# A change to a kernel

A Trainium2 kernel in raw Bass. Each change is traced through the code before it is run; then its result is given, and at the end why.

## The inputs

The reference program's inputs, by name, type and shape:

~~~text
x: float32 [64, 32, 256]
itok_B_0_7: int32 [64]
fside_8xS_0: float32 [8, 32]
itok_B_0_15: int32 [64]
L0_cond_weights: float32 [8, 32, 32]
L0_ffn_U: float32 [8, 256, 64]
L0_ffn_V: float32 [8, 64, 256]
L0_ffn_W1: float32 [256, 256]
L0_ffn_b1: float32 [256]
L0_ffn_W2: float32 [256, 8]
L0_ffn_b2: float32 [8]
L1_cond_W: float32 [16, 256, 256]
L1_cond_b: float32 [16, 256]
L1_ffn_gate_w: float32 [64, 256]
L1_ffn_w_gate: float32 [64, 176, 256]
L1_ffn_w_up: float32 [64, 176, 256]
L1_ffn_w_down: float32 [64, 256, 176]
L1_ffn_sh_gate: float32 [352, 256]
L1_ffn_sh_up: float32 [352, 256]
L1_ffn_sh_down: float32 [256, 352]
~~~

## The kernel

This version passes the check below. Parts that the changes do not touch are left out, as marked.

~~~python
from contextlib import ExitStack
import concourse.bass as bass
from concourse import mybir
F32 = mybir.dt.float32
BF16 = mybir.dt.bfloat16
I32 = mybir.dt.int32
U32 = mybir.dt.uint32
ALU = mybir.AluOpType
ACT = mybir.ActivationFunctionType
AX = mybir.AxisListType
P = 128
B, S, D = 64, 32, 256
N = B * S
NS0, NS1 = 8, 16
K0, R0 = 8, 64
E, TOPK, F, FS = 64, 6, 176, 352
CAP = 2 * ((N * TOPK + E - 1) // E)
DC = D // P
G = 4
GT = N // G
TG = GT // P
TT = N // P
BG = B // G
BT = P // S
KR = K0 * R0
KC = KR // P
TJ = CAP // P
H = P // 2
SPACED = CAP + H
SLOTS = E * SPACED
RW = 272
TOK, WGT, EID = D, D + 1, D + 1 + TOPK
QP = 32
K3 = 3 * QP
SR = 8
UN = 8
FR, FT = P, F - P
CU = 64
WROW = DC * (FR + CU + FT + FR) + D
SCH = [(0, P), (P, P), (2 * P, FS - 2 * P)]
UE = 4
NW = 16
UL = 8
E1 = E + UL
WIDTHS4 = [160, 216, 280, CAP]
WIDTHS5 = [144, 184, 248, 312, CAP]
USED, UNUSED, LANDED = range(3)
READ = 4
assert TJ * P == CAP and G * GT == N
def program(nc, x, xT, idq0, idb0, idb1, w0, fs0, W1, b1, W2, b2, VT, UT, cW, cb, gT, wblk, wdt, sgu, sd, out):
    ctx = ExitStack()
    with ctx:
        def sb(name, shape, dt=F32):
            return ctx.enter_context(nc.sbuf_tensor(name, shape, dt))
        def sem(name):
            return ctx.enter_context(nc.semaphore(name))
        slots_d = nc.dram_tensor("slot_rows", [E1 * SPACED, RW], F32).ap()
        acc = [nc.dram_tensor(f"acc{j}", [N, D], F32).ap() for j in range(2)]
        ident = sb("ident", [P, P])
        identb = sb("identb", [P, P], BF16)
        tri = sb("tri", [P, P], BF16)
        onesb = sb("onesb", [P, P], BF16)
        sel = sb("sel", [3 * K0, KR], BF16)
        iota64 = sb("iota64", [P, E])
        e_off = sb("e_off", [P, E1])
        pcol = sb("pcol", [P, 1])
        iota_i = sb("iota_i", [P, E], I32)
        e_off_i = sb("e_off_i", [P, E1], I32)
        pcol_i = sb("pcol_i", [P, 1], I32)
        tokid = sb("tokid", [P, TT], I32)
        zrow = sb("zrow", [P, D])
        blank = sb("blank", [H, RW])
        i_q0 = sb("i_q0", [P, TT], I32)
        f_q0 = sb("f_q0", [P, TT])
        i_b0 = sb("i_b0", [K3, B], I32)
        i_b1 = sb("i_b1", [K3, B], I32)
        f_b0 = sb("f_b0", [K3, B])
        f_b1 = sb("f_b1", [K3, B])
# ... lines 79 to 125 left out
        OH = sb("OH", [P, TOPK, TG * E])
        M = sb("M", [P, TG * E], BF16)
        mc = sb("mc", [P, TG + 1, E], BF16)
        sa = sb("sa", [P, TG * E])
        sc = sb("sc", [P, TG * E])
        slf = sb("slf", [P, TOPK, TG])
        sli = sb("sli", [P, 2, TOPK, TG], I32)
        sil = sb("sil", [P, len(SCH), GT])
        hs = sb("hs", [P, len(SCH), GT])
        wall = hs[:, 0, 0:NS0 * S].rearrange("p (n s) -> p n s", s=S)
        gath0 = sil[:, 0, 0:TT * S].rearrange("p (t s) -> p t s", s=S)
        wb2 = sb("wb2", [P, 2, WROW])
        wt4 = sb("wt4", [P, UE, D])
        wt_more = sb("wt_more", [P, 3, D])
        facts = sb("facts", [P, 3, E1], I32)
        unused = sb("unused", [P, E1])
        tiles_f = sb("tiles_f", [P, E])
        seen = sb("seen", [P, E])
        fl = sb("fl", [P, E])
        onesf = sb("onesf", [P, E])
        last_wait = sb("last_wait", [P, 2], I32)
        sids = sb("sids", [P, SR, TJ], I32)
        wcol = sb("wcol", [P, SR, TJ])
        wk = sb("wk", [P, TJ, TOPK])
        cw_flat = cw[:, :, :, :].rearrange("p s k n -> p (s k n)")
        xg = cw_flat[:, 0:UE * TJ * RW].rearrange("p (u j d) -> p u j d", j=TJ, d=RW)
        xgT2 = sb("xgT2", [P, 2, DC, CAP])
        xgT = [xgT2[:, 0, :, :], xgT2[:, 1, :, :]] + [t[:, 0:DC * CAP].rearrange("p (k n) -> p k n", n=CAP) for t in (
            x_g[:, :, :].rearrange("p t d -> p (t d)"), xT_g[:, :, :].rearrange("p k n -> p (k n)"))]
        sg = sb("sg", [P, 2, CAP])
        ones_and_sums = xgT2[:, :, :, :].rearrange("p a k n -> p (a k n)").bitcast(BF16)
        OHb = ones_and_sums[:, 0:TOPK * TG * E].rearrange("p (k n) -> p k n", n=TG * E)
        OHt = ones_and_sums[:, TOPK * TG * E:(TOPK + 3) * TG * E].rearrange("p (k n) -> p k n", n=TG * E)
        hh = sb("hh", [P, 2, 2, CAP])
        yo = [t[:, b * TJ * D:(b + 1) * TJ * D].rearrange("p (j d) -> p j d", d=D)
              for t in (sil[:, :, :].rearrange("p c n -> p (c n)"), OH[:, :, :].rearrange("p k n -> p (k n)")) for b in range(2)]
        yin = [cw_flat[:, h * TT * D:(h + 1) * TT * D].rearrange("p (t d) -> p t d", d=D) for h in (1, 0)]
        assert UE * TJ * RW <= TT * D
# ... lines 164 to 167 left out
        wt_later = [W1s[:, 0, :], W1s[:, 1, :]] + [t[:, :, :].rearrange("p t e -> p (t e)") for t in (Ls, Lm)] + [sa[:, :], sc[:, :], wt_more[:, 0, :], wt_more[:, 1, :]]
        wt_later += [past_rows[:, 4 * WROW + i * D:4 * WROW + (i + 1) * D] for i in range(3)] + [wt_more[:, 2, :]]
        wt = [wt4[:, i, :] for i in range(UE)] + wt_later
        bank = [ctx.enter_context(nc.psum_tensor(f"bank{i}", [P, 512], F32)) for i in range(8)]
        bankb = bank[1][:, :].bitcast(BF16)
        COND = [6, 7, 2, 3]
        GUB = [0, 2, 4]
        SDB = [(7, 6), (7, 0)]
        def gcol(b, k, lo, n):
            o = k * (FR + CU + FT + FR) + lo
            return wb[b][:, o:o + n]
        def g_first(b, k): return gcol(b, k, 0, FR)
        def rest(b, k): return gcol(b, k, FR, CU + FT)
        def u_first(b, k): return gcol(b, k, FR + CU + FT, FR)
        def down_first(b): return wb[b][:, WROW - D:WROW]
        s_tick = sem("tick")
        s_const = sem("consts_made")
# ... lines 185 to 194 left out
        s_hp = sem("hidden_in_psum")
# ... lines 196 to 214 left out
        s_cp = sem("cond_rows_in_psum")
# ... lines 216 to 227 left out
        s_pair = sem("slots_ready")
# ... lines 229 to 235 left out
        s_flags = sem("flags_ready")
# ... lines 237 to 241 left out
        s_xg = [sem(f"expert_rows_loaded{i}") for i in range(UE)]
# ... lines 243 to 254 left out
        s_wz2 = sem("later_short_weights_padded")
        s_fin = sem("output_ready")
        s_out = sem("output_stored")
        def by_pieces(eng, used, work, done):
            with eng.If(used > P):
                work(0, P)
                with eng.If(used > P + H):
                    work(1, P)
                    with eng.If(used > 2 * P):
                        with eng.If(used > 2 * P + H):
                            work(2, P)
                        with eng.Else():
                            work(2, H)
                    with eng.Else():
                        eng.sem_inc(done or s_tick, 16)
                with eng.Else():
                    work(1, H)
                    eng.sem_inc(done or s_tick, 16)
            with eng.Else():
                with eng.If(used > H):
                    work(0, P)
                with eng.Else():
                    work(0, H)
                eng.sem_inc(done or s_tick, 32)
        def notes(eng):
            known = {}
            def get(what, e, u):
                lead = u % READ
                if (what, u - lead) not in known:
                    for old in [k for k in known if k[0] == what and k[1] < u - 3 * READ]:
                        del known[old]
                    known[what, u - lead] = nc.values_load_multi_w_load_instructions(
                        facts[0:1, what, bass.ds(e - lead, READ)], engines=[eng.engine],
                        skip_runtime_bounds_check_because="a count of rows clamped to 1 to CAP, or a row number clamped to the table by the minimum with CAP")[1]
                return known[what, u - lead][lead]
            return get
        def all_steps(step):
            for e in range(E):
                step(e, e, first=e == 0)
        def in_rounds(eng, step):
            with eng.Fori(0, E // UL) as i:
                for u in range(UL):
                    step(i * UL + u, u)
        def weights(eng, e, b):
            eng.dma_start(wb[b], wblk[bass.ds(e, 1), :, :].rearrange("a p n -> p (a n)")).then_inc(s_wb[b], 16)
            eng.dma_start(wt[b][0:FT], wdt[bass.ds(e, 1), :, :].rearrange("a p n -> p (a n)")).then_inc(s_wb[b], 16)
        block = ctx.enter_context(nc.Block())
        LAND0 = 6
        @block.sync
        def _(sp):
            sp.sem_inc(s_xp, 2 * UE)
            sp.sem_inc(s_ids2, 2 * UE)
            sp.dma_start(i_q0[:, :], idq0).then_inc(s_ids, 16)
            sp.dma_start(i_b0[:, :], idb0.to_broadcast([K3, B])).then_inc(s_ids, 16)
# ... lines 309 to 322 left out
            def cond_weights(g, t):
                for q in range(BT):
                    m = t * BT + q
                    which = sp.value_load(i_b1[0:1, g * BG + m:g * BG + m + 1], min_val=0, max_val=NS1 - 1)
                    sp.dma_start(cw[:, m, :, :], cW[bass.ds(which, 1), :, :].rearrange("a (k p) n -> p (a k) n", p=P)).then_inc(s_cw[t], 16)
            sp.wait_ge(s_ids, 48)
            for t in range(TG):
# ... lines 330 to 333 left out
            for g in range(G - 1):
                sp.wait_ge(s_mix, 2 * g + 2)
                sp.dma_start(x_g[:, :, :], x[(g + 1) * GT:(g + 2) * GT, :].rearrange("(t p) d -> p t d", p=P)).then_inc(s_x, 16)
                sp.wait_ge(s_x1, 2 * g + 2)
                sp.dma_start(xT_g[:, :, :], xT[:, (g + 1) * GT:(g + 2) * GT].rearrange("(k p) n -> p k n", p=P)).then_inc(s_xT, 16)
                for t in range(TG):
                    sp.wait_ge(s_cp, TG * g + t + 1)
                    cond_weights(g + 1, t)
            sp.wait_ge(s_wz, 1)
            weights(sp, 0, 0)
            weights(sp, 1, 1)
            sp.wait_ge(s_up, DC * G)
            weights(sp, 2, 2)
            weights(sp, 3, 3)
            sp.wait_ge(s_const, 3)
            sp.wait_ge(s_flags, 2)
            get = notes(sp)
            def fill(e, u):
                sp.dma_start(slots_d[bass.ds(get(UNUSED, e, u), H), :], blank[:, :]).then_inc(s_unused[u % UN], 16)
            for e in range(UL):
                fill(e, e)
            sp.wait_ge(s_wz2, 1)
            sp.wait_ge(s_mix, DC * G)
            sp.wait_ge(s_cp, TG * G)
            sp.wait_ge(s_x1p, 2 * G)
            for e in range(UE, NW):
                weights(sp, e, e)
            for g in range(G):
                sp.wait_ge(s_scat[g], 16 * TOPK * TG)
            def loads(e, u):
                def load(j, rows):
                    sp.dma_start(xg[0:rows, u % UE, j, :], slots_d[bass.ds(e * SPACED + j * P, rows), :]).then_inc(s_xg[u % UE], 16)
                used = get(USED, e, u)
                sp.wait_ge(s_unused[u % UN], (16 // UN) * (e - u % UN + UN))
                sp.sem_inc(s_tick, 1)
                by_pieces(sp, used, load, s_xg[u % UE])
            def step(e, u):
                sp.wait_ge(s_xp, 2 * e + 2)
                sp.wait_ge(s_ids2, 2 * e + 2)
                sp.sem_inc(s_tick, 1)
                loads(e, u)
                fill(e + UL, u + UL)
            in_rounds(sp, step)
            for j in range(2):
                sp.wait_ge(s_land, LAND0 + E + 1 + j)
# ... lines 379 to 386 left out
        def _(pool):
# ... lines 388 to 404 left out
            pool.affine_select(out=selv, in_=selv, compare_op=ALU.is_ge, fill=0.0, base=0,
                               pattern=[[-3, K0], [0, R0]], channel_multiplier=1)
            pool.iota(blank[:, TOK:TOK + 1].bitcast(I32), [[0, 1]], base=N, channel_multiplier=1).then_inc(s_const, 1)
            pool.wait_ge(s_const, 3)
            pool.affine_select(out=selv, in_=selv, compare_op=ALU.is_ge, fill=0.0, base=2,
# ... lines 410 to 415 left out
            pool.wait_ge(s_x1, 2)
            pool.wait_ge(s_const, 5)
            for j in range(2):
                pool.dma_start(acc[j].rearrange("(p r) d -> p r d", p=P),
                               zrow[:, :].unsqueeze(1).to_broadcast([P, N // P, D])).then_inc(s_acc[j], 16)
            for g in range(G):
                pool.wait_ge(s_pair, 2 * (g + 1))
                for t in range(TG):
                    for k in range(TOPK):
                        pool.indirect_dma_start(slots_d, bass.IndirectOffsetOnAxis(sli[:, g % 2, k, t:t + 1], 0),
                                                ctok[:, g % 2, t, :], None, bounds_check=SLOTS - 1, oob_is_err=False)\
                            .then_inc(s_scat[g], 16)
            pool.wait_ge(s_flags, 3)
            get = notes(pool)
            def scatters(e, u):
                def scatter(j, rows):
                    if j == 1:
                        pool.wait_ge(s_ys, 2 * e + 3)
                        pool.sem_inc(s_tick, 1)
                    if j == 2:
                        pool.wait_ge(s_yv, e + 2)
                        pool.sem_inc(s_tick, 1)
                    pool.indirect_dma_start(acc[u % 2], bass.IndirectOffsetOnAxis(sids[0:rows, u % SR, j:j + 1], 0),
                                            yo[u % UE][0:rows, j, :], None, bounds_check=N - 1, oob_is_err=False, compute_op=ALU.add).then_inc(s_acc[u % 2], 16)
                used, landed = get(USED, e, u), pool.value_load(facts[0:1, LANDED, bass.ds(e, 1)], min_val=16, max_val=16 * (TJ * E + TJ))
                pool.wait_ge(s_acc[u % 2], landed)
                pool.sem_inc(s_land, 1)
                pool.wait_ge(s_ys, 2 * e + 2)
                pool.sem_inc(s_tick, 1)
                by_pieces(pool, used, scatter, None)
            def step(e, u):
                scatters(e, u)
# ... lines 448 to 453 left out
        def _(act):
            act.sem_inc(s_ys, 1)
            def mixed(g):
                act.wait_ge(s_mix, 2 * g + 1)
                act.activation(h0T[:, 0, :], bank[0][:, :], ACT.Copy).then_inc(s_h0, 1)
            def base_rows(g):
                for h in range(2):
                    act.wait_ge(s_x1p, 2 * g + h + 1)
                    act.activation(base[:, g * TG + 2 * h:g * TG + 2 * h + 2, :],
                                   bank[4 + h][:, :].rearrange("p (t d) -> p t d", d=D), ACT.Copy).then_inc(s_base, 1)
            def hidden(g):
                for c in range(DC):
                    act.wait_ge(s_hp, 2 * g + 1 + c)
                    act.activation(hT[:, c, :], bank[2 + c][:, :], ACT.Relu, bias=b1s[:, c:c + 1]).then_inc(s_h, 1)
            def group(g):
# ... lines 469 to 477 left out
                if g >= 2:
                    act.wait_ge(s_scat[g - 2], 16 * TOPK * TG)
                for t in (0, 2):
                    act.wait_ge(s_cp, TG * g + t + 1)
                    act.activation(ctok[:, g % 2, t, 0:D], bank[COND[t]][:, 0:D], ACT.Copy).then_inc(s_cta, 1)
                act.wait_ge(s_cTp, 2 * g + 1)
# ... lines 484 to 492 left out
            def tokens(e, u):
                act.wait_ge(s_xp, 2 * (e + UE) + 1)
                act.activation(xgT[u % UE][:, 0, :], bank[0][:, 0:CAP], ACT.Copy).then_inc(s_xs, 1)
            mixed(0)
            hidden(0)
            for g in range(G):
                group(g)
            for g in range(G):
                for c, (lo, n) in enumerate(SCH):
                    if g == G - 1 and c == 2:
                        tokens(0, 0)
                    act.wait_ge(s_sh, len(SCH) * g + c + 1)
                    if g:
                        act.wait_ge(s_hs, len(SCH) * (g - 1) + c + 1)
                    act.activation(sil[0:n, c, :], bank[GUB[c]][0:n, :], ACT.Silu).then_inc(s_sil, 1)
                    if g == 0 and c == 1:
                        base_rows(G - 1)
            def step(e, u, first=False):
                if not first:
                    act.wait_ge(s_hh, 2 * e)
                act.wait_ge(s_gu, 3 * e + 1)
                act.activation(sg[:, 0, :], bank[2][:, 0:CAP], ACT.Silu).then_inc(s_sg, 1)
                act.wait_ge(s_gu, 3 * e + 2)
                act.activation(sg[0:FT, 1, :], bank[4][0:FT, 0:CAP], ACT.Silu).then_inc(s_sg, 1)
                if not first:
                    rows_out(e - 1, u - 1)
                if not (isinstance(e, int) and e >= E - 2):
                    tokens(e + 2, u + 2)
                if not first and e - 1 < E - NW:
                    weights(act, e - 1 + NW, (u - 1) % NW)
            def rows_out(e, u):
                act.wait_ge(s_ids2, 2 * (e + UE) + 2)
                act.wait_ge(s_land, LAND0 + e - 1)
                for j in range(2):
                    act.wait_ge(s_dp, 2 * e + 1 + j)
                    act.activation(yo[u % UE][:, j, :], bank[5 + j][:, 0:D], ACT.Copy, scale=wcol[:, u % SR, j:j + 1]).then_inc(s_ys, 1)
            tokens(1, 1)
            all_steps(step)
            rows_out(E - 1, E - 1)
        @block.vector
        def _(dve):
            v = nc.vector
            links = [0]
            def link(ins):
                links[0] += 1
                ins.then_inc(s_v, 1)
                dve.wait_ge(s_v, links[0])
            def mixed(g):
                dve.wait_ge(s_mix, 2 * g + 2)
                v.tensor_copy(h0T[:, 1, :], bank[1][:, :]).then_inc(s_h0, 1)
            dve.sem_inc(s_yv, 1)
            v.memset(mc[:, :, :], 0.0)
            v.memset(unused[:, :], 0.0)
            v.memset(ctok[:, :, :, EID + TOPK:RW], 0.0)
            v.memset(gath0[:, :, :], 0.0)
            v.memset(fs3[:, :], 0.0)
# ... lines 549 to 565 left out
            def mixing(lo, hi):
                for n in range(NS0):
                    link(v.copy_predicated(gath0[:, lo:hi, :], maskq[:, n, lo:hi].unsqueeze(2).to_broadcast([P, hi - lo, S]),
                                           wall[:, n, :].unsqueeze(1).to_broadcast([P, hi - lo, S])))
                for q in range(BT):
                    last = v.tensor_copy(bd[q * S:(q + 1) * S, lo:hi, q * S:(q + 1) * S], gath0[q * S:(q + 1) * S, lo:hi, :])
                last.then_inc(s_dve0, 1)
            def biases(lo, hi):
                v.tensor_tensor(bias0[:, lo:hi, :], f_b0[:, lo:hi].unsqueeze(2).to_broadcast([K3, hi - lo, S]),
                                fs3[:, :].unsqueeze(1).to_broadcast([K3, hi - lo, S]), ALU.mult).then_inc(s_bias0, 1)
            dve.wait_ge(s_wall, 16 * (BT + 1))
            mixing(0, TG)
# ... lines 578 to 586 left out
            def cond_bias():
                dve.wait_ge(s_w, 16 * 8)
                link(v.tensor_copy(cb3[0:NS1, :], cbs[:, :]))
                link(v.tensor_tensor(cbr[:, :], cbs[:, :], cb3[0:NS1, :], ALU.subtract))
                link(v.tensor_copy(cb3[QP:QP + NS1, :], cbr[:, :]))
                link(v.tensor_copy(cbs[:, :], cb3[QP:QP + NS1, :]))
                link(v.tensor_tensor(cbr[:, :], cbr[:, :], cbs[:, :], ALU.subtract))
                v.tensor_copy(cb3[2 * QP:2 * QP + NS1, :], cbr[:, :]).then_inc(s_cb3, 1)
            def shared_hidden(g, c):
                n = SCH[c][1]
                dve.wait_ge(s_sil, len(SCH) * g + c + 1)
                v.tensor_tensor(hs[0:n, c, :], sil[0:n, c, :], bank[GUB[c] + 1][0:n, :], ALU.mult).then_inc(s_hs, 1)
            def shared_add(g, halves=range(2)):
                for h in halves:
                    dve.wait_ge(s_sdp, 2 * g + h + 1)
                    rows2 = base[:, g * TG + 2 * h:g * TG + 2 * h + 2, :]
                    v.tensor_tensor(rows2, rows2, bank[SDB[g == G - 1][h]][:, :].rearrange("p (t d) -> p t d", d=D), ALU.add).then_inc(s_sb, 1)
            def slots_begun():
                link(v.tensor_tensor(sc[:, :], sc[:, :], sa[:, :], ALU.add))
                link(v.tensor_tensor(OH[:, :, :], OHb[:, :, :], sc[:, :].unsqueeze(1).to_broadcast([P, TOPK, TG * E]), ALU.mult))
            def slots_summed(g):
                link(v.reduce_sum(slf[:, :, :], OH[:, :, :].rearrange("p k (t e) -> p k t e", e=E), AX.X))
                v.tensor_copy(sli[:, g % 2, :, :], slf[:, :, :]).then_inc(s_pair, 1)
            def choice_weights(g):
                dve.wait_ge(s_m8e, 2 * g + 2)
                link(v.reduce_sum(zs[:, :], Lm[:, :, :], AX.X))
                link(v.reciprocal(zs[:, :], zs[:, :]))
                link(v.tensor_tensor(v8m[:, :, :], v8m[:, :, :], zs[:, :].unsqueeze(2).to_broadcast([P, TG, 8]), ALU.mult))
                link(v.reduce_sum(s6[:, :], v8m[:, :, 0:TOPK], AX.X))
                link(v.tensor_scalar(s6[:, :], s6[:, :], 1e-20, None, ALU.add))
                link(v.reciprocal(s6[:, :], s6[:, :]))
                v.tensor_copy(ctok[:, g % 2, :, EID:EID + TOPK], i8f[:, :, 0:TOPK])
                v.tensor_tensor(ctok[:, g % 2, :, WGT:WGT + TOPK], v8m[:, :, 0:TOPK],
                                s6[:, :].unsqueeze(2).to_broadcast([P, TG, TOPK]), ALU.mult).then_inc(s_pair, 1)
            def group(g):
                last_group = g == G - 1
# ... lines 623 to 641 left out
                for c in range(KC):
                    if g and c == 2:
                        slots_summed(g - 1)
                    elif c == 2:
                        v.tensor_scalar(ohb[:, :, :], f_b1[:, :].unsqueeze(2).to_broadcast([K3, B, S]), pm[:, 0:1], None, ALU.is_equal).then_inc(s_cb3, 1)
                    dve.wait_ge(s_vx, KC * g + c + 1)
                    dve.wait_ge(s_spr, KC * g + c + 1)
                    v.tensor_tensor(z[:, c, :], spread[:, c % 2, :], bank[4 + c][:, :], ALU.mult).then_inc(s_z, 1)
                if g == 0:
                    biases(BG, B)
                dve.wait_ge(s_xT, 16 * g + 16)
                for c in range(DC):
                    dve.wait_ge(s_up, DC * g + c + 1)
                    v.tensor_tensor(x1T[:, c, :], xT_g[:, c, :], bank[c][:, :], ALU.add).then_inc(s_x1, 1)
                if g >= 2:
                    dve.wait_ge(s_scat[g - 2], 16 * TOPK * TG)
                for t in (1, 3):
                    dve.wait_ge(s_cp, TG * g + t + 1)
                    v.tensor_copy(ctok[:, g % 2, t, 0:D], bank[COND[t]][:, 0:D]).then_inc(s_ctv, 1)
                v.tensor_copy(ctok[:, g % 2, :, TOK].bitcast(I32), tokid[:, g * TG:(g + 1) * TG])
# ... lines 662 to 695 left out
                dve.wait_ge(s_rk, g + 1)
                v.tensor_scalar(sa[:, :], bank[6][:, TG * E:2 * TG * E], float(CAP), float(SLOTS), ALU.is_ge, ALU.mult)
                v.tensor_tensor(sc[:, :].rearrange("p (t e) -> p t e", e=E), bank[6][:, TG * E:2 * TG * E].rearrange("p (t e) -> p t e", e=E),
                                e_off[:, 0:E].unsqueeze(1).to_broadcast([P, TG, E]), ALU.add).then_inc(s_rkr, 1)
                if last_group:
                    last = v.tensor_scalar(unused[:, 0:E], bank[6][:, 0:E], float(CAP), None, ALU.min)
                    last.then_inc(s_fl, 1)
                dve.wait_ge(s_rkr, g + 1)
                if last_group:
                    slots_begun()
                    slots_summed(g)
                    shared_hidden(0, 1)
                    shared_hidden(0, 2)
                    choice_weights(g)
            for g in range(G):
                group(g)
            steps = [1]
            def flink(ins):
                steps[0] += 1
                ins.then_inc(s_fl, 1)
                dve.wait_ge(s_fl, steps[0])
            dve.wait_ge(s_fl, 1)
            v.tensor_scalar(facts[:, USED, 0:E], unused[:, 0:E], 1.0, None, ALU.max).then_inc(s_flags, 1)
            v.tensor_tensor(facts[:, UNUSED, :], unused[:, :], e_off[:, :], ALU.add).then_inc(s_flags, 1)
            v.tensor_scalar(fl[:, :], unused[:, 0:E], P + 0.5, None, ALU.is_ge)
            flink(v.tensor_scalar(tiles_f[:, :], unused[:, 0:E], 2 * P + 0.5, None, ALU.is_ge))
            flink(v.tensor_tensor(tiles_f[:, :], tiles_f[:, :], fl[:, :], ALU.add))
            flink(v.tensor_scalar(tiles_f[:, :], tiles_f[:, :], 1.0, None, ALU.add))
            for u in range(2):
                last = v.tensor_tensor_scan(seen[:, u:E:2], onesf[:, 0:E:2], tiles_f[:, u:E:2], 0.0, ALU.mult, ALU.add)
            flink(last)
            flink(v.tensor_tensor(fl[:, :], seen[:, :], tiles_f[:, :], ALU.subtract))
            v.tensor_scalar(facts[:, LANDED, 0:E], fl[:, :], 16.0, 16.0, ALU.mult, ALU.add)
            v.tensor_scalar(last_wait[:, :], seen[:, E - 2:E], 16.0, 16.0, ALU.mult, ALU.add).then_inc(s_flags, 1)
            dve.wait_ge(s_hp, DC * G)
            dve.wait_ge(s_cp, TG * G)
            dve.wait_ge(s_pair, 2 * G)
            for t in wt_later:
                last = v.memset(t, 0.0)
            last.then_inc(s_wz2, 1)
            dve.wait_ge(s_base, 2 * G)
            shared_add(0)
            def tokens(e, u):
                dve.wait_ge(s_xp, 2 * (e + UE) + 2)
                v.tensor_copy(xgT[u % UE][:, 1, :], bank[1][:, 0:CAP]).then_inc(s_xv, 1)
            for g in range(1, G):
                for c in range(len(SCH)):
                    if g == G - 1 and c == 2:
                        tokens(0, 0)
                    shared_hidden(g, c)
                if g < G - 1:
                    shared_add(g)
            def slots(e, u):
                if not (isinstance(e, int) and e < SR):
                    dve.wait_ge(s_land, LAND0 + e - 6)
                    dve.sem_inc(s_tick, 1)
                v.tensor_copy(sids[:, u % SR, :], xg[:, u % UE, :, TOK].bitcast(I32)).then_inc(s_ids2, 1)
                if u:
                    dve.wait_ge(s_ids2, 2 * (e + UE) + 1)
                    dve.sem_inc(s_tick, 1)
                v.scalar_tensor_tensor(wk[:, :, :], xg[:, u % UE, :, EID:EID + TOPK], iota64[:, bass.ds(e, 1)],
                                       xg[:, u % UE, :, WGT:WGT + TOPK], ALU.is_equal, ALU.mult).then_inc(s_wk, 1)
                dve.wait_ge(s_wk, e + 1)
                dve.sem_inc(s_tick, 1)
                v.reduce_sum(wcol[:, u % SR, :], wk[:, :, :], AX.X).then_inc(s_ids2, 1)
            def rows_out(e, u):
                dve.wait_ge(s_ids2, 2 * (e + UE) + 2)
                dve.wait_ge(s_land, LAND0 + e - 1)
                dve.wait_ge(s_dp, 2 * e + 2)
                v.tensor_scalar(yo[u % UE][:, 2, :], bank[7][:, 0:D], wcol[:, u % SR, 2:3], None, ALU.mult).then_inc(s_yv, 1)
            def step(e, u, first=False):
                dve.wait_ge(s_gu, 3 * e + 2)
                dve.wait_ge(s_sg, 2 * e + 2)
                v.tensor_tensor(hh[0:FT, u % 2, 1, :], sg[0:FT, 1, :], bank[4][CU:CU + FT, 0:CAP], ALU.mult).then_inc(s_hh, 1)
                dve.wait_ge(s_gu, 3 * e + 3)
                v.tensor_tensor(hh[:, u % 2, 0, :], sg[:, 0, :], bank[3][:, 0:CAP], ALU.mult).then_inc(s_hh, 1)
                if not first:
                    rows_out(e - 1, u - 1)
# ... lines 774 to 785 left out
            for j in range(2):
                for q in range(G):
# ... lines 788 to 792 left out
                    part = base[:, q * TG:(q + 1) * TG, :]
                    v.tensor_tensor(part, part, yin[j][:, q * TG:(q + 1) * TG, :], ALU.add).then_inc(s_fin if j else s_cv, 1)
        @block.tensor
        def _(pe):
# ... lines 797 to 799 left out
            def vx_part(o, c):
                return mm(bank[4 + o][:, :], VTs[:, c, o * P:(o + 1) * P], h0T[:, c, :], start=c == 0, stop=c == DC - 1)
            def vx(o):
                vx_part(o, 0)
                vx_part(o, 1).then_inc(s_vx, 1)
            def mix(g):
                pe.wait_ge(s_x, 16 * g + 16)
                for c in range(DC):
                    for t in range(TG):
                        mm(bank[c][:, t * P:(t + 1) * P], x_g[:, t, c * P:(c + 1) * P], bd[:, g * TG + t, :], start=t == 0, stop=False)
                    if g == 0:
                        pe.wait_ge(s_bias0, 1)
                    mm(bank[c][:, :], onesb[0:K3, :], bias0[:, g * BG:(g + 1) * BG, :].rearrange("p b s -> p (b s)"),
                       start=False, stop=True).then_inc(s_mix, 1)
            def base_rows(g):
                for h in range(2):
                    for c in range(DC):
                        for t in (2 * h, 2 * h + 1):
                            last = tr(bank[4 + h][:, (t % 2) * D + c * P:(t % 2) * D + (c + 1) * P], x1T[:, c, t * P:(t + 1) * P], ident[:, :])
                    last.then_inc(s_x1p, 1)
            def layer1(g):
                if g == 0:
                    pe.wait_ge(s_w, 16 * 8)
                pe.wait_ge(s_h0, 2 * g + 2)
                for o in range(DC):
                    for c in range(DC):
                        last = mm(bank[2 + o][:, :], W1s[:, c, o * P:(o + 1) * P], h0T[:, c, :], start=c == 0, stop=c == DC - 1)
                    last.then_inc(s_hp, 1)
                if g:
                    pe.wait_ge(s_base, 2 * g)
                vx(0)
            def group(g):
# ... lines 832 to 848 left out
                def spread_alpha(c):
                    if c >= 2:
                        pe.wait_ge(s_spr, KC * g + c - 1)
                    mm(bank[2 + c % 2][:, :], sel[:, c * P:(c + 1) * P], alT[:, :], start=True, stop=True).then_inc(s_sp, 1)
# ... lines 853 to 865 left out
                def cond(tiles):
# ... lines 867 to 870 left out
                    for c in range(DC):
                        pe.wait_ge(s_x1, 2 * g + c + 1)
                        for t in tiles:
# ... lines 874 to 877 left out
                            if c == DC - 1:
                                last.then_inc(s_cp, 1)
                def condT(t):
                    pe.wait_ge(s_ctv if t % 2 else s_cta, 2 * g + t // 2 + 1)
                    for c in range(DC):
                        last = tr(bank[t // 2][:, c * 2 * P + (t % 2) * P:c * 2 * P + (t % 2 + 1) * P], ctok[:, g % 2, t, c * P:(c + 1) * P], ident[:, :])
                    if t % 2:
                        last.then_inc(s_cTp, 1)
                def router(t):
                    pe.wait_ge(s_cTv if t >= 2 else s_cTa, g + 1)
                    for c in range(DC):
                        last = mm(bank[6][:, t * E:(t + 1) * E], cTs[:, g, c, t * P:(t + 1) * P], gTs[:, c, :], start=c == 0, stop=c == DC - 1)
                    if t == TG - 1:
                        last.then_inc(s_rp, 1)
# ... lines 892 to 921 left out
            def shared_chunk(g, s_):
                lo, n = SCH[s_]
                if g == 0:
                    if s_ == 0:
                        pe.wait_ge(s_ws, 16 * (1 + len(SCH)))
                    if s_ == 2:
                        pe.wait_ge(s_base, 2 * G)
                else:
                    pe.wait_ge(s_hs, len(SCH) * (g - 1) + s_ + 1)
                for a in range(2):
                    for c in range(DC):
                        last = mm(bank[GUB[s_] + a][0:n, :], sgus[:, c, a, lo:lo + n], cTs[:, g, c, :],
                                  start=c == 0, stop=c == DC - 1)
                last.then_inc(s_sh, 1)
            def shared_down(g, tiles):
                for t in tiles:
                    if t == 0:
                        pe.wait_ge(s_hs, len(SCH) * (g + 1))
                    if t % 2 == 0 and g and (g < G - 1 or t == 0):
                        pe.wait_ge(s_sb, 2 * (g - 1) + t // 2 + 1)
                    if t == 2 and g == 0:
                        pe.wait_ge(s_fl, 1)
                    for s_, (lo, n) in enumerate(SCH):
                        last = mm(bank[SDB[g == G - 1][t // 2]][:, (t % 2) * D:(t % 2 + 1) * D], hs[0:n, s_, t * P:(t + 1) * P], sds[0:n, s_, :],
                                  start=s_ == 0, stop=s_ == len(SCH) - 1)
                    if t % 2:
                        last.then_inc(s_sdp, 1)
# ... lines 949 to 953 left out
            shared_chunk(1, 0)
            shared_down(0, range(TG))
            get = notes(pe)
            def tokens(e, u):
                def turn(c, j):
                    return tr(bank[c][:, j * P:(j + 1) * P], xg[:, u % UE, j, c * P:(c + 1) * P], ident[:, :])
                used = get(USED, e, u)
                pe.wait_ge(s_xg[u % UE], (16 * TJ // UE) * (e - u % UE + UE))
                if u:
                    pe.wait_ge(s_xs, e)
                    pe.wait_ge(s_xv, e)
                pe.sem_inc(s_tick, 1)
                with pe.If(used > 2 * P):
                    for c in range(DC):
                        turn(c, 2)
                with pe.Else():
                    pe.sem_inc(s_tick, 1)
                for c in range(DC):
                    turn(c, 0)
                    turn(c, 1).then_inc(s_xp, 1)
            def step(e, u, first=False):
                b = u % NW
                used = get(USED, e, u)
                pe.wait_ge(s_wb[b], 32 * (e // NW + 1))
                if isinstance(e, int) and e == E - 1:
                    pe.wait_ge(s_xs, e + 1)
                    pe.wait_ge(s_xv, e + 1)
                if not first:
                    pe.wait_ge(s_sg, 2 * e - 1)
                pe.sem_inc(s_tick, 1)
                def gate_up(n):
                    for o, w, m in ((2, g_first, FR), (4, rest, CU + FT), (3, u_first, FR)):
                        if not first and o != 2:
                            pe.wait_ge(s_hh, 2 * e - 1 if o == 4 else 2 * e)
                        for c in range(DC):
                            ins = mm(bank[o][0:m, 0:n], w(b, c), xgT[u % UE][:, c, 0:n], start=c == 0, stop=c == DC - 1)
                        ins.then_inc(s_gu, 1)
                def by_widths(widths):
                    if len(widths) == 1:
                        gate_up(widths[0])
                        return
                    mid = len(widths) // 2
                    with pe.If(used > widths[mid - 1]):
                        by_widths(widths[mid:])
                    with pe.Else():
                        by_widths(widths[:mid])
                by_widths(WIDTHS5 if u % 16 < 9 and u > 1 else WIDTHS4)
                if not first:
                    down(e - 1, u - 1)
                if not (isinstance(e, int) and e >= E - 2):
                    tokens(e + 2, u + 2)
                if first:
                    shared_down(G - 1, [0, 1])
            def down(e, u):
                def tile(j):
                    o = bank[5 + j][:, 0:D]
                    mm(o, hh[:, u % 2, 0, j * P:(j + 1) * P], down_first(u % NW), start=True, stop=False)
                    return mm(o, hh[:, u % 2, 1, j * P:(j + 1) * P], wt[u % NW], start=False, stop=True)
                used = get(USED, e, u)
                if u == E - 1:
                    pe.wait_ge(s_hh, 2 * e + 2)
                if isinstance(e, int) and e == 0:
                    pe.wait_ge(s_sb, 2 * (G - 1) + 1)
                pe.wait_ge(s_ys, 2 * e + 1)
                pe.wait_ge(s_yv, e + 1)
                pe.sem_inc(s_tick, 1)
                with pe.If(used > P):
                    tile(0).then_inc(s_dp, 1)
                    with pe.If(used > 2 * P):
                        tile(2)
                    with pe.Else():
                        pe.sem_inc(s_tick, 1)
                    tile(1).then_inc(s_dp, 1)
                with pe.Else():
                    tile(0).then_inc(s_dp, 2)
            for g in range(1, G):
                shared_chunk(g, 1)
                if g == G - 1:
                    pe.wait_ge(s_flags, 2)
                    pe.wait_ge(s_hs, len(SCH) * g + 1)
                    pe.sem_inc(s_tick, 1)
                    tokens(0, 0)
                shared_chunk(g, 2)
                if g < G - 1:
                    shared_chunk(g + 1, 0)
                    shared_down(g, range(TG))
            tokens(1, 1)
            pe.wait_ge(s_hs, len(SCH) * G)
            pe.wait_ge(s_sb, 2 * (G - 1))
            all_steps(step)
            shared_down(G - 1, [2])
            down(E - 1, E - 1)
            shared_down(G - 1, [3])
IN = ["x", "xT", "idq0", "idb0", "idb1", "w0", "fs0", "W1", "b1", "W2", "b2", "VT", "UT", "cW", "cb", "gT", "wblk", "wdt", "sgu", "sd"]
def kernel(x, itok_B_0_7, fside_8xS_0, itok_B_0_15, L0_cond_weights, L0_ffn_U, L0_ffn_V, L0_ffn_W1, L0_ffn_b1,
# ... lines 1049 to 1055 left out
    def packed(w_gate, w_up, w_down):
        g = np.asarray(w_gate).transpose(0, 2, 1).reshape(E, DC, P, F).transpose(0, 2, 1, 3)
        u = np.asarray(w_up).transpose(0, 2, 1).reshape(E, DC, P, F).transpose(0, 2, 1, 3)
        gap = np.zeros((E, P, DC, CU - FT), g.dtype)
        gu = np.concatenate([g, gap, u[..., FR:], u[..., :FR]], axis=3).reshape(E, P, WROW - D)
        d = np.asarray(w_down).transpose(0, 2, 1)
        return np.concatenate([gu, d[:, :FR]], axis=2), d[:, FR:]
# ... lines 1063 to 1079 left out
    for name in IN:
        a = np.ascontiguousarray(arrays[name])
        arrays[name] = a
        aps.append(nc.dram_tensor(f"in_{name}", a.shape, mybir.dt.from_np(a.dtype), kind="ExternalInput").ap())
    out = nc.dram_tensor("out_y", (N, D), F32, kind="ExternalOutput").ap()
# ... lines 1085 to 1088 left out
~~~

## The check

Each version is built for the chip and then run in the instruction-level simulator with its race detector on. The run must end, and the outputs must be finite and agree with the reference within bounds. A version can fail by a data race, a semaphore race, a deadlock, NaN or inf, wrong values, a read of memory that it has not written, or a refusal by the build. The simulator fills memory that was never written with NaN and refuses most reads of bytes that still belong to an earlier tile.

## Change 1, to the kernel above

~~~diff
--- before.py
+++ after.py
@@ -42,9 +42,25 @@
 NW = 16
 UL = 8
 E1 = E + UL
-WIDTHS4 = [160, 216, 280, CAP]
-WIDTHS5 = [144, 184, 248, 312, CAP]
-USED, UNUSED, LANDED = range(3)
+KEY = 256
+HIGH = KEY * 512
+FREE = E - UE
+def rank_of(e):
+    if e == E - 1:
+        return FREE - 1
+    k = (e - UE) // 2
+    return FREE - 2 - k if e % 2 else k
+def most_rows(e):
+    return CAP if e < UE else min(CAP, N * TOPK // (rank_of(e) + 1))
+def widths(e):
+    if e < UE:
+        return [144, 184, 248, 312, CAP]
+    p = (FREE - rank_of(e) - 0.5) / FREE
+    mean = N * TOPK / E
+    usual = mean + mean / 3 * (p ** 0.135 - (1 - p) ** 0.135) / 0.1975
+    top = most_rows(e)
+    return sorted({min(top, max(H, round((usual + more) / 8) * 8)) for more in (-8, 8, 32)} | {top})
+USED, UNUSED, LANDED, EXPERT = range(4)
 READ = 4
 assert TJ * P == CAP and G * GT == N
 def program(nc, x, xT, idq0, idb0, idb1, w0, fs0, W1, b1, W2, b2, VT, UT, cW, cb, gT, wblk, wdt, sgu, sd, out):
@@ -55,6 +71,7 @@
         def sem(name):
             return ctx.enter_context(nc.semaphore(name))
         slots_d = nc.dram_tensor("slot_rows", [E1 * SPACED, RW], F32).ap()
+        by_expert = slots_d.rearrange("(e s) d -> e s d", s=SPACED)
         acc = [nc.dram_tensor(f"acc{j}", [N, D], F32).ap() for j in range(2)]
         ident = sb("ident", [P, P])
         identb = sb("identb", [P, P], BF16)
@@ -137,7 +154,7 @@
         wb2 = sb("wb2", [P, 2, WROW])
         wt4 = sb("wt4", [P, UE, D])
         wt_more = sb("wt_more", [P, 3, D])
-        facts = sb("facts", [P, 3, E1], I32)
+        facts = sb("facts", [P, 4, E1], I32)
         unused = sb("unused", [P, E1])
         tiles_f = sb("tiles_f", [P, E])
         seen = sb("seen", [P, E])
@@ -285,7 +302,7 @@
                         del known[old]
                     known[what, u - lead] = nc.values_load_multi_w_load_instructions(
                         facts[0:1, what, bass.ds(e - lead, READ)], engines=[eng.engine],
-                        skip_runtime_bounds_check_because="a count of rows clamped to 1 to CAP, or a row number clamped to the table by the minimum with CAP")[1]
+                        skip_runtime_bounds_check_because="a count of rows clamped to 1 to CAP, a row number clamped to the table by the minimum with CAP, or the number of an expert")[1]
                 return known[what, u - lead][lead]
             return get
         def all_steps(step):
@@ -346,8 +363,8 @@
             weights(sp, 2, 2)
             weights(sp, 3, 3)
             sp.wait_ge(s_const, 3)
-            sp.wait_ge(s_flags, 2)
-            get = notes(sp)
+            sp.wait_ge(s_flags, 3)
+            get, first = notes(sp), notes(sp)
             def fill(e, u):
                 sp.dma_start(slots_d[bass.ds(get(UNUSED, e, u), H), :], blank[:, :]).then_inc(s_unused[u % UN], 16)
             for e in range(UL):
@@ -357,13 +374,13 @@
             sp.wait_ge(s_cp, TG * G)
             sp.wait_ge(s_x1p, 2 * G)
             for e in range(UE, NW):
-                weights(sp, e, e)
+                weights(sp, first(EXPERT, e, e), e)
             for g in range(G):
                 sp.wait_ge(s_scat[g], 16 * TOPK * TG)
             def loads(e, u):
                 def load(j, rows):
-                    sp.dma_start(xg[0:rows, u % UE, j, :], slots_d[bass.ds(e * SPACED + j * P, rows), :]).then_inc(s_xg[u % UE], 16)
-                used = get(USED, e, u)
+                    sp.dma_start(xg[0:rows, u % UE, j, :], by_expert[bass.ds(expert, 1), j * P:j * P + rows, :].rearrange("a p d -> p (a d)")).then_inc(s_xg[u % UE], 16)
+                used, expert = get(USED, e, u), get(EXPERT, e, u)
                 sp.wait_ge(s_unused[u % UN], (16 // UN) * (e - u % UN + UN))
                 sp.sem_inc(s_tick, 1)
                 by_pieces(sp, used, load, s_xg[u % UE])
@@ -425,7 +442,7 @@
                         pool.indirect_dma_start(slots_d, bass.IndirectOffsetOnAxis(sli[:, g % 2, k, t:t + 1], 0),
                                                 ctok[:, g % 2, t, :], None, bounds_check=SLOTS - 1, oob_is_err=False)\
                             .then_inc(s_scat[g], 16)
-            pool.wait_ge(s_flags, 3)
+            pool.wait_ge(s_flags, 4)
             get = notes(pool)
             def scatters(e, u):
                 def scatter(j, rows):
@@ -519,13 +536,15 @@
                 if not (isinstance(e, int) and e >= E - 2):
                     tokens(e + 2, u + 2)
                 if not first and e - 1 < E - NW:
-                    weights(act, e - 1 + NW, (u - 1) % NW)
+                    weights(act, get(EXPERT, e - 1 + NW, u - 1 + NW), (u - 1) % NW)
             def rows_out(e, u):
                 act.wait_ge(s_ids2, 2 * (e + UE) + 2)
                 act.wait_ge(s_land, LAND0 + e - 1)
                 for j in range(2):
                     act.wait_ge(s_dp, 2 * e + 1 + j)
                     act.activation(yo[u % UE][:, j, :], bank[5 + j][:, 0:D], ACT.Copy, scale=wcol[:, u % SR, j:j + 1]).then_inc(s_ys, 1)
+            act.wait_ge(s_flags, 3)
+            get = notes(act)
             tokens(1, 1)
             all_steps(step)
             rows_out(E - 1, E - 1)
@@ -714,8 +733,43 @@
                 steps[0] += 1
                 ins.then_inc(s_fl, 1)
                 dve.wait_ge(s_fl, steps[0])
+            def in_order():
+                part = [OH[:, :, :].rearrange("p k n -> p (k n)")[:, i * E:(i + 1) * E] for i in range(6)]
+                key, rest, place, ids, count = part[0:5]
+                top, low = part[5][:, 0:E // 2], part[5][:, E // 2:E]
+                flink(v.tensor_scalar(ids, iota64[:, :], -1.0, float(E), ALU.mult, ALU.add))
+                flink(v.scalar_tensor_tensor(key, unused[:, 0:E], float(KEY), ids, ALU.mult, ALU.add))
+                flink(v.tensor_copy(place[:, 0:UE], key[:, 0:UE]))
+                flink(v.memset(key[:, 0:UE], 0.0))
+                flink(v.tensor_scalar(rest, key, -1.0, float(HIGH), ALU.mult, ALU.add))
+                flink(v.memset(rest[:, 0:UE], 0.0))
+                for r in range(FREE // 16 + 1):
+                    v.max(top[:, 8 * r:8 * r + 8], key)
+                    flink(v.max(low[:, 8 * r:8 * r + 8], rest))
+                    if r < FREE // 16:
+                        v.scalar_tensor_tensor(key, key, top[:, 8 * r + 7:8 * r + 8], key, ALU.is_lt, ALU.mult)
+                        flink(v.scalar_tensor_tensor(rest, rest, low[:, 8 * r + 7:8 * r + 8], rest, ALU.is_lt, ALU.mult))
+                v.tensor_copy(place[:, UE:E:2], top[:, 0:FREE // 2])
+                v.tensor_scalar(place[:, UE + 1:E - 1:2], low[:, 1:FREE // 2], -1.0, float(HIGH), ALU.mult, ALU.add)
+                flink(v.tensor_scalar(place[:, E - 1:E], low[:, 0:1], -1.0, float(HIGH), ALU.mult, ALU.add))
+                whole = count.bitcast(I32)
+                flink(v.tensor_scalar(whole, place, 1.0 / KEY, 0.1, ALU.mult, ALU.add))
+                flink(v.tensor_copy(unused[:, 0:E], whole))
+                flink(v.scalar_tensor_tensor(ids, unused[:, 0:E], float(-KEY), place, ALU.mult, ALU.add))
+                flink(v.tensor_scalar(iota64[:, :], ids, -1.0, float(E), ALU.mult, ALU.add))
+                flink(v.tensor_scalar(e_off[:, 0:E], iota64[:, :], float(SPACED), None, ALU.mult))
+            def make_room():
+                dve.wait_ge(s_hp, DC * G)
+                dve.wait_ge(s_cp, TG * G)
+                dve.wait_ge(s_pair, 2 * G)
+                for t in wt_later:
+                    last = v.memset(t, 0.0)
+                last.then_inc(s_wz2, 1)
             dve.wait_ge(s_fl, 1)
+            make_room()
+            in_order()
             v.tensor_scalar(facts[:, USED, 0:E], unused[:, 0:E], 1.0, None, ALU.max).then_inc(s_flags, 1)
+            v.tensor_copy(facts[:, EXPERT, 0:E], iota64[:, :]).then_inc(s_flags, 1)
             v.tensor_tensor(facts[:, UNUSED, :], unused[:, :], e_off[:, :], ALU.add).then_inc(s_flags, 1)
             v.tensor_scalar(fl[:, :], unused[:, 0:E], P + 0.5, None, ALU.is_ge)
             flink(v.tensor_scalar(tiles_f[:, :], unused[:, 0:E], 2 * P + 0.5, None, ALU.is_ge))
@@ -727,12 +781,6 @@
             flink(v.tensor_tensor(fl[:, :], seen[:, :], tiles_f[:, :], ALU.subtract))
             v.tensor_scalar(facts[:, LANDED, 0:E], fl[:, :], 16.0, 16.0, ALU.mult, ALU.add)
             v.tensor_scalar(last_wait[:, :], seen[:, E - 2:E], 16.0, 16.0, ALU.mult, ALU.add).then_inc(s_flags, 1)
-            dve.wait_ge(s_hp, DC * G)
-            dve.wait_ge(s_cp, TG * G)
-            dve.wait_ge(s_pair, 2 * G)
-            for t in wt_later:
-                last = v.memset(t, 0.0)
-            last.then_inc(s_wz2, 1)
             dve.wait_ge(s_base, 2 * G)
             shared_add(0)
             def tokens(e, u):
@@ -963,11 +1011,12 @@
                     pe.wait_ge(s_xs, e)
                     pe.wait_ge(s_xv, e)
                 pe.sem_inc(s_tick, 1)
-                with pe.If(used > 2 * P):
-                    for c in range(DC):
-                        turn(c, 2)
-                with pe.Else():
-                    pe.sem_inc(s_tick, 1)
+                if most_rows(e) > 2 * P:
+                    with pe.If(used > 2 * P):
+                        for c in range(DC):
+                            turn(c, 2)
+                    with pe.Else():
+                        pe.sem_inc(s_tick, 1)
                 for c in range(DC):
                     turn(c, 0)
                     turn(c, 1).then_inc(s_xp, 1)
@@ -988,16 +1037,16 @@
                         for c in range(DC):
                             ins = mm(bank[o][0:m, 0:n], w(b, c), xgT[u % UE][:, c, 0:n], start=c == 0, stop=c == DC - 1)
                         ins.then_inc(s_gu, 1)
-                def by_widths(widths):
-                    if len(widths) == 1:
-                        gate_up(widths[0])
+                def by_widths(each):
+                    if len(each) == 1:
+                        gate_up(each[0])
                         return
-                    mid = len(widths) // 2
-                    with pe.If(used > widths[mid - 1]):
-                        by_widths(widths[mid:])
+                    mid = len(each) // 2
+                    with pe.If(used > each[mid - 1]):
+                        by_widths(each[mid:])
                     with pe.Else():
-                        by_widths(widths[:mid])
-                by_widths(WIDTHS5 if u % 16 < 9 and u > 1 else WIDTHS4)
+                        by_widths(each[:mid])
+                by_widths(widths(e))
                 if not first:
                     down(e - 1, u - 1)
                 if not (isinstance(e, int) and e >= E - 2):
@@ -1019,17 +1068,18 @@
                 pe.sem_inc(s_tick, 1)
                 with pe.If(used > P):
                     tile(0).then_inc(s_dp, 1)
-                    with pe.If(used > 2 * P):
-                        tile(2)
-                    with pe.Else():
-                        pe.sem_inc(s_tick, 1)
+                    if most_rows(e) > 2 * P:
+                        with pe.If(used > 2 * P):
+                            tile(2)
+                        with pe.Else():
+                            pe.sem_inc(s_tick, 1)
                     tile(1).then_inc(s_dp, 1)
                 with pe.Else():
                     tile(0).then_inc(s_dp, 2)
             for g in range(1, G):
                 shared_chunk(g, 1)
                 if g == G - 1:
-                    pe.wait_ge(s_flags, 2)
+                    pe.wait_ge(s_flags, 1)
                     pe.wait_ge(s_hs, len(SCH) * g + 1)
                     pe.sem_inc(s_tick, 1)
                     tokens(0, 0)
~~~

### Trace

1. The diff in order:
- Constants: `KEY`, `HIGH` = 131072, `FREE` = 60; `rank_of`, `most_rows`, `widths`; a fourth fact row, `EXPERT`.
- `by_expert`: a view of `slots_d`, [72, 448, 272]. `facts` becomes [128, 4, 72].
- SP: waits `s_flags` 3, keeps two caches (`get`, `first`), loads weights 4..15 and slot rows by expert number.
- Pool: waits `s_flags` 4.
- ACT: waits `s_flags` 3, fetches later weights by expert number.
- DVE: `in_order` on `OH`, `unused`, `iota64`, `e_off`; `make_room` moved ahead of it; an extra `s_flags` increment.
- PE: third-tile branches depend on `most_rows(e)`, widths on `widths(e)`; its `s_flags` wait becomes 1.

2. Flag counts. DVE now issues USED (1), EXPERT (2), UNUSED (3), and LANDED with `last_wait` (4). SP reads UNUSED, EXPERT and USED after 3. Pool reads LANDED after 4. ACT reads only EXPERT after 3. PE reads only USED after 1. Every increment comes from DVE, whose queue the Trainium skill gives as strict FIFO, so each count names one prefix. DVE's later writes to `facts` touch other rows than the one PE reads. This closes.

3. Do the keys stay exact? `ids` = 64 − iota runs 64..1. `key` = 256·count + id is at most 384·256 + 64 = 98368, below 2^24, and `HIGH` exceeds it. Keys are distinct and positive. `rest` = HIGH − key is positive too. Columns 0..3 are saved into `place`, then zeroed in both arrays, so they can never beat a free expert. At most 32 of the 60 free entries are taken, so zeros never surface.

4. The extraction loop runs r = 0..3 (60 // 16 + 1 = 4). `top` and `low` hold 32 columns each, and r = 3 writes 24..31, which fits. For r = 0, `top[:, 7:8]` is the eighth largest; `(key < scalar) * key` zeroes exactly eight because keys are distinct. After r = 2, 24 are gone and 36 remain. Is `top` visible to the mask, given that its `v.max` has no link? The following `flink(v.max(low...))` waits on a later instruction of the same FIFO engine, and so covers it. The in-place `key` update is likewise followed by a linked `rest` update. Closed.

5. Does `place` cover every position once? `place[:, 4:64:2]` has 30 columns from `top[:, 0:30]`. `place[:, 5:63:2]` has 29 from `low[:, 1:30]`. `place[:, 63:64]` takes `low[:, 0:1]`. Thirty largest plus thirty smallest make 60 without overlap. Ranks: e = 4 gives 0; e = 62 gives 29; e = 5 gives 58, the second smallest, `low[1]`; e = 61 has k = 28 and gives 30, `low[29]`; e = 63 gives 59. All agree with `rank_of`.

6. Decoding: `place`/256 + 0.1 is the count plus 0.104 to 0.35. Truncation and rounding to nearest both give the count. It goes through `count.bitcast(I32)` into `unused[:, 0:E]`, linked. `ids` = place − 256·count returns 1..64, and `iota64` = 64 − ids is the expert number. `e_off[:, 0:E]` = expert·448. Each is linked before its reader. `unused` and `e_off` beyond column 64 keep their old contents, so fills 64..71 go to the spare regions.

7. Overwritten tables. `iota64` is read later by `slots`, as `iota64[:, bass.ds(e, 1)]` against the EID columns; it needs the expert at position e, and now has it. `e_off` was read for `sc` before `slots_begun`. Some earlier users may be left out, but any that shape the choice or the ranks precede `dve.wait_ge(s_rk, g + 1)` causally.

8. `OH` as scratch: the last reader, `reduce_sum(slf...)` in `slots_summed(3)`, is linked. `OH` is also `yo[2]` and `yo[3]`. Their writers wait `s_dp` for e = 2 or 3, which depends on rows that SP loads after `s_flags` 3, after all of `in_order`. The six parts occupy 384 of 1536 columns. No collision.

9. Does moving `make_room` make a cycle? It waits `s_hp`, `s_cp` and `s_pair`, whose increments come from PE group work and earlier DVE work. PE waits `s_flags` only at g == G − 1 of the shared loop, and ACT only after its shared loop. DVE issues the flags before `dve.wait_ge(s_base, 2 * G)`, and needs none of the blocked work. In the old order only DVE's own `s_fl` waits stood between, so the readers of `wt_later` are ordered by the same waits as before. No cycle and no lost order.

10. SP's caches. Before the loop `first` holds EXPERT blocks 4, 8, 12 as constants. If the same cache served `loads`, the key (EXPERT, 4) would return a stale pre-loop value inside `Fori`; the separate `get` prevents that. In the loop, (EXPERT, 0) and (EXPERT, 4) are loaded afresh. The highest block is 60..63, inside written columns. Extra values fetched are 12 for `first` and 8 for `get`. Whether the register supply holds that is not stated by the Trainium skill; this remains a residue.

11. Slot rows: position e loads `by_expert[expert, j*128 : j*128+rows]`, shape [rows, 272], matching `xg[0:rows, ...]`. Its fill started at expert·448 + count for 64 rows; 384 + 64 = 448 stays in the region. `s_unused[u % UN]` for e = 0 asks 16, for e = 8 asks 32, and for e = 63 asks 2·(63 − 7 + 8) = 128: fills are issued by position, so the wait names the right one. Scatters are all waited for earlier.

12. Weights: positions 0..3 remain experts 0..3. Position 4 goes in slot 4 through `first`. ACT at e = 1 loads position 16 into slot 0, at e = 48 position 63 into slot 15. `step` on PE uses `u % NW`. These agree.

13. Are dropped third tiles safe? The expert of rank r has at most 12288/(r+1) rows. `most_rows` ≤ 256 needs r ≥ 47, giving at most 256, so `used > 2 * P` would be false anyway. DVE still reads `bank[7]`, holding older finite results, as in a false branch. LANDED counts come from the permuted counts, matching `by_pieces`.

14. Widths: rank 59 gives [64, 72, 204]; the top equals the bound, so `used` never exceeds it. Columns past n in banks 2, 3 and 4 hold earlier finite values; loaded rows past `used` carry ids from N up and are dropped by `bounds_check=N - 1`. Tops such as 261 are odd, whereas all previous widths were multiples of 8. `mm` is left out; the Trainium skill limits a matmul output to one 2 KiB bank and states no parity rule. This is a second residue.

15. No fault is established. The riskiest new access is the expert-indexed slot load, closed by `sp.wait_ge(s_flags, 3)` together with the position-ordered `s_unused` wait. The remaining doubt lies with registers on SP and odd matmul widths, both a matter for the build. The forecast is a pass.

Verdict before the run: it passes the check (chance of passing: 79 in 100).

### Result

The version passed the check. It also gave the right result on a Trainium2 chip.

## Why change 1 passed

A near version produced NaN or inf:

~~~text
NonfiniteError: slot_rows has 7888 nan elements, 45.3125%
~~~

From that version to this one:

~~~diff
--- before.py
+++ after.py
@@ -365,5 +365,5 @@
             sp.wait_ge(s_const, 3)
             sp.wait_ge(s_flags, 3)
-            get = notes(sp)
+            get, first = notes(sp), notes(sp)
             def fill(e, u):
                 sp.dma_start(slots_d[bass.ds(get(UNUSED, e, u), H), :], blank[:, :]).then_inc(s_unused[u % UN], 16)
@@ -375,5 +375,5 @@
             sp.wait_ge(s_x1p, 2 * G)
             for e in range(UE, NW):
-                weights(sp, get(EXPERT, e, e), e)
+                weights(sp, first(EXPERT, e, e), e)
             for g in range(G):
                 sp.wait_ge(s_scat[g], 16 * TOPK * TG)
~~~

The break is in the cache of `notes`. `get` loads a block of four facts only if `(what, u - lead)` is not yet in `known`. Before the loop SP asks EXPERT for positions 4 to 15, so keys 4, 8 and 12 hold constants. `in_rounds` emits its body once, with u = 0..7 and e = i * UL + u. There `get(EXPERT, e, u)` uses keys 0 and 4.

With one shared cache, key 4 is already known, and the deletion test `k[1] < u - 3 * READ` never drops it. In every round, u = 4..7 would then load the slot rows of the experts at positions 4..7. That is right only in round 0. `get, first = notes(sp), notes(sp)` keeps the two uses apart, so the loop reloads key 4 from `facts` each round.

The near version differs only there. `used` was fresh while `expert` was stale, so a load could run past that expert's rows and its 64 blank rows. The message fits: 7888 / 272 = 29 whole rows, and 45.3125% of a 64-row piece is 29 rows. Which position did it is not named; it was a u = 5 or u = 7 trip after round 0, because positions 4 and 6 hold the two largest free counts and no later load there can run past them. UNUSED is safe: keys 0 and 4 are filled before the loop, 8 and 12 inside it. The rule comes from the code; the message confirms it.

The trace in hindsight. The forecast was right. Step 10 decided it: it named the stale key (EXPERT, 4) that a shared cache would return and the separate `get` that prevents it, which is the near version's fault. Step 11 added the matching fill and load arithmetic. The 98368 key bound, the 30 + 29 + 1 places, the 16, 32 and 128 waits, rank 47 giving 256 rows, and [64, 72, 204] all hold. The doubt over the extra values fetched on SP is settled for this kernel by the build, the simulator run and the separate chip run. The build also accepted matmul widths such as 261, but nothing shown says that such a branch was taken. Step 14 rested on `mm`, which is left out; step 7 allowed for unseen earlier readers of the rewritten tables.

To carry over. When a value cached while a loop body is emitted is also fetched before that loop, check whether the key tells the two apart: here a key by u alone would have frozen a pre-loop expert number for every round.
